# A change to a kernel

A Trainium2 kernel in raw Bass. Each change is traced through the code before it is run; then its result is given, and at the end why.

## The inputs

From the reference program:

~~~python
kernel_name = 'mk_seq_preln_d4_jaxref_r8_8fc7a2'
~~~

The reference program's inputs, by name, type and shape:

~~~text
L0_attn_x: float32 [4, 512, 128]
L0_attn_g1: float32 [128]
L0_attn_b1: float32 [128]
L0_attn_Wqkv_a: float32 [128, 384]
L0_attn_bqkv_a: float32 [384]
L0_attn_Wp_a: float32 [128, 128]
L0_attn_bp_a: float32 [128]
L0_attn_Wqkv_s: float32 [128, 384]
L0_attn_bqkv_s: float32 [384]
L0_attn_Wo_s: float32 [128, 128]
L0_attn_bo_s: float32 [128]
L0_attn_Wo: float32 [128, 128]
L0_attn_bo: float32 [128]
L0_attn_gm: float32 [128]
L0_attn_bm: float32 [128]
L0_attn_W1: float32 [128, 512]
L0_attn_b1m: float32 [512]
L0_attn_W2: float32 [512, 128]
L0_attn_b2m: float32 [128]
L0_ffn_gate_w: float32 [8, 128]
L0_ffn_experts_gate_up: float32 [8, 352, 128]
L0_ffn_experts_down: float32 [8, 128, 176]
L0_ffn_shared_gate_w: float32 [352, 128]
L0_ffn_shared_up_w: float32 [352, 128]
L0_ffn_shared_down_w: float32 [128, 352]
L0_ffn_shared_expert_gate_w: float32 [1, 128]
L1_attn_ln_g: float32 [128]
L1_attn_ln_b: float32 [128]
L1_attn_qkv_w: float32 [384, 128]
L1_attn_qkv_b: float32 [384]
L1_attn_gate_w: float32 [128, 128]
L1_attn_gate_b: float32 [128]
L1_attn_proj_w: float32 [128, 128]
L1_attn_proj_b: float32 [128]
L1_ffn_gate_w: float32 [16, 128]
L1_ffn_gate_bias: float32 [16]
L1_ffn_Wg: float32 [16, 64, 128]
L1_ffn_Wu: float32 [16, 64, 128]
L1_ffn_Wd: float32 [16, 128, 64]
L1_ffn_Ws_g: float32 [128, 128]
L1_ffn_Ws_u: float32 [128, 128]
L1_ffn_Ws_d: float32 [128, 128]
L2_attn_ln_w: float32 [128]
L2_attn_ln_b: float32 [128]
L2_attn_Wi: float32 [64, 128]
L2_attn_bi: float32 [64]
L2_attn_Wf: float32 [64, 128]
L2_attn_bf: float32 [64]
L2_attn_Wz: float32 [64, 128]
L2_attn_bz: float32 [64]
L2_attn_Wo: float32 [64, 128]
L2_attn_bo: float32 [64]
L2_attn_Wp: float32 [128, 64]
L2_attn_bp: float32 [128]
L2_ffn_W_fc: float32 [512, 128]
L2_ffn_W_proj: float32 [128, 512]
L3_attn_wq: float32 [128, 128]
L3_attn_bq: float32 [128]
L3_attn_wk: float32 [128, 128]
L3_attn_bk: float32 [128]
L3_attn_wv: float32 [128, 128]
L3_attn_bv: float32 [128]
L3_attn_wo: float32 [128, 128]
L3_attn_bo: float32 [128]
L3_ffn_router_w: float32 [128, 8]
L3_ffn_router_b: float32 [8]
L3_ffn_w1: float32 [8, 128, 512]
L3_ffn_b1: float32 [8, 512]
L3_ffn_gate: float32 [8, 512]
L3_ffn_w2: float32 [8, 512, 128]
L3_ffn_b2: float32 [8, 128]
L3_ffn_sw1: float32 [128, 256]
L3_ffn_sb1: float32 [256]
L3_ffn_sgate: float32 [256]
L3_ffn_sw2: float32 [256, 128]
L3_ffn_sb2: float32 [128]
L3_ffn_shared_weight: float32 []
L3_ffn_ln_g: float32 [128]
L3_ffn_ln_b: float32 [128]
~~~

## The kernel

This version passes the check below. Parts that the changes do not touch are left out, as marked.

~~~python
from contextlib import ExitStack
import numpy as np
import concourse.bass as bass
from concourse import mybir
F32 = mybir.dt.float32
BF16 = mybir.dt.bfloat16
ALU = mybir.AluOpType
ACT = mybir.ActivationFunctionType
AX = mybir.AxisListType
P = 128
B, L, D, H = 2, 512, 128, 16
E = D // H
NT = B * L // P
TPB = L // P
TOK = B * L
PASSES = 2
HALF = 512
VW = 32
PICK = 4 * E + 4
GROUPS = H // 4
SCALE = float(E) ** -0.5
NEG = -1e30
EPS = 1e-5
SPIKE_STEPS = 5
Q_PARTS = (0, 0, 1, 1, 0, 2)
K_PARTS = (0, 1, 0, 1, 2, 0)
STACK = 96
M_ROW = 96
MOE = {"L0": dict(blocks=14, experts=8, table=9, topk=2, glu=True),
# ... lines 30 to 77 left out
    nothing = np.full((P, P), NEG)
# ... lines 79 to 168 left out
    n0 = MOE["L0"]["blocks"] * P
    gu = g["L0_ffn_experts_gate_up"]
    gate = padded(np.concatenate([gu[:, :176].reshape(-1, D), g["L0_ffn_shared_gate_w"]], 0).T, n0)
# ... lines 172 to 175 left out
    gate = np.concatenate([g["L1_ffn_Wg"].reshape(-1, D), g["L1_ffn_Ws_g"]], 0).T
# ... lines 177 to 199 left out
    last = (n - 1) // 4
# ... lines 201 to 205 left out
def program(nc, T, at, shapes, stop=99):
    with ExitStack() as ctx, ExitStack() as ctx_loop:
        def sb(name, shape, dt=F32):
            return ctx.enter_context(nc.sbuf_tensor(name, shape, dt))
        sems = {}
        def S(name):
            if name not in sems:
                sems[name] = phase["sems"].enter_context(nc.semaphore(name.replace(".", "_")))
            return sems[name]
        ONCE = {n: ctx.enter_context(nc.semaphore(n)) for n in
                ("rows_in", "cf_in", "cb_in", "ones_in", "wall_L0", "wall_L1", "wall_L2", "wall_L3",
                 "zero_in", "v_ready", "half_ready", "stack_zero", "q_zero")}
        PS = ctx.enter_context(nc.psum_tensor("PS", [P, 8, 512], F32))
        X = sb("X", [P, NT, D])
        A = sb("A", [P, NT, D])
        A2 = sb("A2", [P, NT, D])
        AT = sb("AT", [P, TOK])
        NTT = sb("NTT", [P, TOK])
        T0 = sb("T0", [P, TOK])
        T1 = sb("T1", [P, TOK])
        T2 = sb("T2", [P, TOK])
        T3 = sb("T3", [P, TOK])
        OT = sb("OT", [P, TOK])
        QS = sb("QS", [P, H, TOK], BF16)
        KS = sb("KS", [P, H, TOK], BF16)
        V = sb("V", [P, NT, H, VW])
        BIG = sb("BIG", [P, GROUPS, TOK])
        PR = sb("PR", [P, 8, 512])
# ... lines 234 to 243 left out
        GM = sb("GM", [P, NT])
# ... lines 245 to 247 left out
        small = sb("small", [P, 8, NT])
        MX = sb("MX", [P, 2, 16])
        MXR = sb("MXR", [P, 2, 16])
        MP = sb("MP", [P, 2, 4, 3, 4], BF16)
        MR = sb("MR", [48, 512], BF16)
        CW = sb("CW", [P, NT, 17])
        CWR = sb("CWR", [P, NT, 17])
        CP = sb("CP", [P, NT, 3, 17], BF16)
        b1g = sb("b1g", [P, 34, 2])
        GB = sb("GB", [P, PER_EXPERT, 2])
        CE = sb("CE", [P, NT])
        zero = sb("zero", [1, 512], BF16)
        vec = sb("vec", [P, 4])
        def parts_of(which, i):
            n = 3 * which + i
            return BIG[:, n // 2, :].bitcast(BF16)[:, (n % 2) * TOK:(n % 2 + 1) * TOK]
        def w(layer, name, a=0, b=None):
            o, n, r = at[layer][name]
            return WALL[layer][0:r, o + a:o + (n if b is None else b)]
        def cf(name, a=0, b=None):
            o, n, r = at["cf"][name]
            return CF[:, o + a:o + (n if b is None else b)]
        def cb(name):
            o, n, r = at["cb"][name]
            return CB[:, o:o + n]
# ... lines 273 to 277 left out
        def half(h):
            return slice(HALF * h, HALF * (h + 1))
        def tile(t):
            return slice(P * t, P * (t + 1))
        def bank(i, n=1):
            return PS[:, i, :] if n == 1 else PS[:, i:i + n, :].rearrange("p a b -> p (a b)")
        def tok(buf):
            return buf[:, :].rearrange("p (t d) -> p t d", t=NT)
        def flat(buf):
            return buf[:, :, :].rearrange("p t d -> p (t d)")
        with nc.Block() as once:
            @once.sync
            def _(sp):
# ... lines 291 to 300 left out
            def _(v):
                v.memset(QS[:, :, :].rearrange("p h t -> p (h t)").bitcast(F32), 0.0).then_inc(ONCE["q_zero"], 1)
            @once.gpsimd
            def _(g):
# ... lines 305 to 309 left out
                g.memset(V[:, :, :, E], 1.0).then_inc(ONCE["v_ready"], 1)
        NORMS = {
# ... lines 312 to 315 left out
            "n1f": (X, False, [(A, AT, None)]),
            "n2": (X, True, [(A2, NTT, (w("L2", "ln_w"), w("L2", "ln_b")))]),
            "n2f": (X, False, [(A, AT, None)]),
# ... lines 319 to 325 stand in the diff
                if before:
                    before(hf)
                for t in range(TPB * hf, TPB * (hf + 1)):
                    v.bn_stats(stats[:, t, :], src[:, t, :]).then_inc(S("norm_stats"), 1)
                v.wait_ge(S("norm_stats"), NT * NORM_AT[k] + TPB * (hf + 1))
                for t in range(TPB * hf, TPB * (hf + 1)):
                    v.bn_aggr(moments[:, t, :], stats[:, t, :]).then_inc(S("norm_moments"), 1)
            def normed(dst, rstd, signal):
                for t in range(NT):
                    if t % TPB == 0:
                        v.wait_ge(S("norm_rstd"), 2 * NORM_AT[k] + t // TPB + 1)
                    v.tensor_scalar(dst[:, t, :], src[:, t, :], moments[:, t, 0:1], small[:, rstd, t:t + 1],
                                    ALU.subtract, ALU.mult).then_inc(S(k + signal), 1)
            if k == "n0":
                normed(A2, 5, "_second")
                normed(A, 1, "_first")
            else:
                if not second or len(turns) == 2:
# ... lines 344 to 355 stand in the diff
                    chain(g.tensor_scalar(small[:, 0, ts], var, EPS, None, ALU.add))
                if NORMS[k][1]:
                    chain(g.tensor_scalar(small[:, 4, ts], var, 1.0 + EPS, EPS * EPS, ALU.mult, ALU.add))
                if first:
                    last = g.tensor_tensor(small[:, 1, ts], small[:, 0, ts], small[:, 7, ts], ALU.pow)
# ... lines 361 to 492 stand in the diff
        def score_1(pe, a, n):
            pl = plan(a)
            G, u = divmod(n, pl["units"])
# ... lines 496 to 498 left out
            if a == "a":
                first = G % TPB == 0
                pe.matmul(bank(b), cb("ident"), cb("mask_q0" if first else "mask_q"), start=True, stop=True, skip_group_check=True)
                for j in range(2):
                    h = 2 * u + j
                    lo = 1 if first else 0
                    last = pe.matmul(PS[:, b, 256 * j + 128 * lo:256 * (j + 1)], QS[0:STACK, h, tile(G)],
                                     KS[0:STACK, h, P * (G - 1 + lo):P * (G + 1)], start=False, stop=True,
                                     skip_group_check=True)
# ... lines 508 to 513 left out
        def max_1(v, a, n):
            pl = plan(a)
# ... lines 516 to 523 left out
        def max_parts(v, a, G, link):
            pl = plan(a)
# ... lines 526 to 528 left out
            m, left = MX[:, G % 2, :], MXR[:, G % 2, :]
# ... lines 530 to 532 left out
            else:
                m, left = (y.rearrange("p (t h) -> p t h", t=4) for y in (m, left))
# ... lines 535 to 549 left out
                    last = pe.transpose(out[0:12, tile(t)], mp[:, 12 * t:12 * (t + 1)], cb("ident"))
# ... lines 551 to 567 left out
        def score_2(pe, a, n):
            pl = plan(a)
# ... lines 570 to 590 left out
        def exp_2(act, a, n):
            pl = plan(a)
# ... lines 593 to 596 left out
        def values(pe, a, i):
            pl = plan(a)
# ... lines 599 to 614 left out
            else:
                bt, g = divmod(G, GROUPS)
                for j in range(4):
                    last = pe.matmul(PS[32 * j:32 * j + 32, 6, :], V[:, TPB * bt + k, 4 * g + j, :],
                                     PR[:, (i * per + j) % 8, :], start=(k == 0), stop=(k == 3),
                                     tile_position=(0, 32 * j))
            last.then_inc(S(a + ".pv"), 1)
# ... lines 622 to 627 stand in the diff
                bt, g = divmod(G, GROUPS)
                i = act.activation(BIG[:, g, half(bt)], bank(6), ACT.Copy)
            i.then_inc(S(a + ".out"), 1)
        def steps(a):
            pl = plan(a)
            n, u = 8 * pl["units"], pl["units"]
            for s in range(-pl["lead"], n):
                one = s + pl["lead"]
                turn = one // u - 1 if one % u == 2 and one >= u and one // u <= 8 else None
# ... lines 637 to 646 stand in the diff
                    turn_max(pe, a, turn)
# ... lines 648 to 652 left out
        def scalar_softmax(act, a):
            pl = plan(a)
# ... lines 655 to 662 left out
        def vector_softmax(v, a, link):
            pl = plan(a)
            for n in range(8 * pl["units"]):
                max_1(v, a, n)
# ... lines 667 to 682 stand in the diff
                    h = 4 * g + j
                    last = pe.matmul(PS[:, i % 2, tile(j)], KS[0:STACK, h, tile(n)], QS[0:STACK, h, tile(n)],
# ... lines 685 to 718 left out
        def vector_linear(v, a):
# ... lines 720 to 726 stand in the diff
                if n % TPB < TPB - 1:
                    v.wait_ge(S(a + ".state"), n - n // TPB + 1)
                    if n >= 1:
                        v.wait_ge(S(a + ".pv"), GROUPS * n)
                    v.tensor_tensor(SM[:, (n + 1) % 2, :], bank(4), cf("block"), ALU.mult
                                    ).then_inc(S(a + ".state_in"), 1)
                for g in range(GROUPS):
# ... lines 734 to 737 left out
                    v.tensor_tensor(PR[:, i % 4, :].rearrange("p (j q) -> p j q", j=4),
# ... lines 739 to 745 stand in the diff
                               ACT.Copy).then_inc(S(a + ".out"), 1)
        def tensor_gather(pe, a):
            pe.wait_ge(S(a + ".out"), 8)
            for hf in range(2):
                for t in range(TPB):
                    for g in range(GROUPS):
                        last = pe.matmul(PS[:, 2 * hf + t // 2, (t % 2) * 4 * PICK + g * PICK:
                                            (t % 2) * 4 * PICK + (g + 1) * PICK],
                                         BIG[:, g, tile(TPB * hf + t)], cf("pick"), start=True, stop=True,
                                         skip_group_check=True)
# ... lines 756 to 759 left out
                    last = pe.transpose(PS[:, 4 + hf, tile(t)], T3[:, tile(TPB * hf + t)], cf("ident"))
# ... lines 761 to 782 left out
        def tensor_back(pe, name, bias, lhs, rhs, depth=1, ready=None):
            for hf in range(2):
# ... lines 785 to 788 left out
                for t in range(TPB):
                    for k in range(depth):
                        last = pe.matmul(PS[:, 4 + hf, tile(t)], lhs(k, TPB * hf + t), rhs(k, TPB * hf + t),
# ... lines 792 to 803 stand in the diff
            gu, dn, t3 = T["in" + m], T["down" + m], 3 * c["table"]
# ... lines 805 to 827 left out
        def tensor_router(pe, m):
# ... lines 829 to 835 stand in the diff
        def tensor_experts(pe, m):
            c = MOE[m]
            units, t3, E1 = 2 * c["blocks"], 3 * c["table"], c["table"]
            tensor_router(pe, m)
            for hf in range(2):
                pe.matmul(bank(6 if hf == 0 else 5), zero[:, 0:P], zero[:, :], start=True, stop=True,
                          skip_group_check=True)
# ... lines 843 to 851 left out
            def front(n, q):
                s = (q // 2) % 2
                hf = q % 2
                if q % 2 == 0:
                    if isinstance(n, int):
                        pe.wait_ge(S(f"{m}.gu{s}"), 32 * (n // 4 + 1))
                    else:
                        i4, _ = n_parts[0]
# ... lines 860 to 959 left out
                    last = pe.transpose(PS[0:E1, 2 + hf, tile(t)], CW[:, TPB * hf + t, 0:E1], cf("ident"))
# ... lines 961 to 1016 left out
        def rank_of(v, link, s, n, k, before, out, scratch, scratch2):
            G = s.shape[1]
# ... lines 1019 to 1049 left out
        def vector_route(v, m, link):
# ... lines 1051 to 1070 left out
                link(v.tensor_tensor(sfc, sc, w("L1", "router1_b").unsqueeze(1).to_broadcast([P, NT, 16]), ALU.add))
# ... lines 1072 to 1121 left out
            n3 = 3 * E1
            cp = CPV(m).rearrange("p t (a e) -> p t a e", a=3)
            cw, left = CW[:, :, 0:E1], CWR[:, :, 0:E1]
# ... lines 1125 to 1139 left out
        def vector_add_experts(v, m, link, hf):
            v.wait_ge(S(m + ".down"), 2 * MOE[m]["blocks"] - 1 + hf)
            ts = slice(TPB * hf, TPB * (hf + 1))
# ... lines 1143 to 1153 left out
        def end_phase():
            phase["block"].close()
            numbers = sorted(x.num for x in sems.values())
            assert numbers == list(range(numbers[0], numbers[0] + len(numbers)))
# ... lines 1158 to 1163 stand in the diff
            sp.dma_start(flat(X), T["x"][bass.ds(pass_ * P, P), :]).then_inc(S("x_in"), 16)
            sync_stacks(sp, "a")
# ... lines 1166 to 1174 left out
        def _(g):
            chain = Link(g, S("gpsimd_chain"))
# ... lines 1177 to 1181 left out
        def _(act):
# ... lines 1183 to 1192 left out
            for m in range(4):
                for hf in range(2):
                    act.wait_ge(S("mlp.up"), 2 * m + hf + 1)
                    act.activation(BIG[:, m, half(hf)], bank((2 * m + hf) % 4), ACT.Gelu,
                                   bias=w("L0", "b1m", m, m + 1)).then_inc(S("mlp.gelu"), 1)
# ... lines 1198 to 1212 left out
        def _(v):
# ... lines 1214 to 1222 left out
            link(v.tensor_scalar(flat(A2), bank(6, 2), w("L0", "bp_a"), None, ALU.add))
            vector_qk(v, "s", link)
            vector_linear(v, "s")
            vector_gather(v, "s", link)
# ... lines 1227 to 1236 stand in the diff
                v.wait_ge(ONCE["wall_L1"], 16)
                vector_norm(v, "n1", lambda hf: vector_add_experts(v, "L0", link, hf))
                vector_qk(v, "l", link)
# ... lines 1240 to 1246 stand in the diff
                    vector_add_experts(v, "L1", link, hf)
        @block.tensor
        def _(pe):
            pe.wait_ge(ONCE["cf_in"], 16)
            pe.wait_ge(ONCE["zero_in"], 1)
            tensor_norm(pe, "n0")
# ... lines 1253 to 1262 left out
            for hf in range(2):
                pe.wait_ge(S("s.ot"), hf + 1)
                pe.matmul(bank(6 + hf), w("L0", "Wo_s"), OT[:, half(hf)], start=True, stop=True
                          ).then_inc(S("s.proj"), 1)
# ... lines 1267 to 1273 stand in the diff
                    if n >= 4:
                        pe.wait_ge(S("mlp.gelu"), n - 3)
                    pe.matmul(bank(n % 4), w("L0", "W1", P * m, P * (m + 1)), T2[:, half(hf)],
                              start=True, stop=True).then_inc(S("mlp.up"), 1)
            pe.wait_ge(S("mlp.gelu"), 8)
# ... lines 1279 to 1281 left out
                tensor_norm(pe, "n0f")
                tensor_experts(pe, "L0")
            if stop > 2:
                tensor_norm(pe, "n1")
# ... lines 1286 to 1291 left out
                tensor_norm(pe, "n1f")
                tensor_experts(pe, "L1")
# ... lines 1294 to 1296 left out
        def _(sp):
# ... lines 1298 to 1305 left out
                             ).then_inc(S("out_done"), 16)
            sp.wait_ge(S("out_done"), 32)
# ... lines 1308 to 1331 stand in the diff
                    g.wait_ge(S("y_moments"), TPB * (hf + 1))
                    chain(g.tensor_scalar(small[:, 0, ts], moments[:, ts, 1], EPS, None, ALU.add))
# ... lines 1334 to 1336 left out
        def _(act):
            link = Link(act, S("scalar_chain"))
            if stop > 4:
                act.wait_ge(ONCE["wall_L2"], 16)
# ... lines 1341 to 1345 left out
                act.activation(T2[:, :], T2[:, :], ACT.Exp).then_inc(S("g.exp"), 1)
                act.wait_ge(S("g.c"), 1)
                act.activation(T3[:, half(1)], T3[:, half(0)], ACT.Tanh).then_inc(S("g.tanh"), 1)
            if stop > 5:
                scalar_norm(act, "n2f")
                for m in range(4):
                    for hf in range(2):
                        n = 2 * m + hf
                        act.wait_ge(S("spk.up"), n + 1)
# ... lines 1355 to 1363 stand in the diff
            if stop > 7:
                scalar_norm(act, "n3f")
# ... lines 1366 to 1368 left out
        def _(v):
            link = Link(v, S("vector_chain"))
            v.wait_ge(ONCE["wall_L3"], 16)
            v.tensor_tensor(b1g[:, :, 0], w("L3", "b1"), w("L3", "gate"), ALU.mult)
            v.tensor_copy(b1g[:, :, 1], w("L3", "gate")).then_inc(S("L3.b1g"), 1)
            if stop > 4:
# ... lines 1375 to 1386 left out
                v.tensor_tensor(T2[:, half(1)], lf, ms[:, 1:513], ALU.subtract).then_inc(S("g.arg"), 1)
# ... lines 1388 to 1390 left out
                v.tensor_tensor_scan(T3[:, half(0)], T2[:, half(1)], T2[:, half(0)], 0.0, ALU.mult, ALU.add
                                     ).then_inc(S("g.c"), 1)
# ... lines 1393 to 1399 stand in the diff
                                           in1=PR[:, n % 4, :], op0=ALU.max, op1=ALU.mult
                                           ).then_inc(S("spk.h"), 1)
                def spikes(hf):
                    v.wait_ge(S("spk.back"), hf + 1)
                    y, u = bank(4 + hf), T3[:, half(hf)]
                    m = [T0[:, half(hf)], T1[:, half(hf)]]
                    v.tensor_scalar(m[0], y, -1.0, None, ALU.mult).then_inc(S("spk.step"), 1)
                    v.wait_ge(S("spk.step"), SPIKE_STEPS * hf + 1)
                    for step in range(1, SPIKE_STEPS):
                        old, new = m[(step - 1) % 2], m[step % 2]
# ... lines 1410 to 1423 stand in the diff
            if stop > 6:
                v.wait_ge(ONCE["wall_L3"], 16)
                vector_norm(v, "n3", spikes)
                vector_qk(v, "f", link)
# ... lines 1428 to 1434 stand in the diff
                vector_experts_3(v, link)
                y = tok(T0)
                for hf in range(2):
                    v.wait_ge(S("L3.mixed"), 2 * L3_EXPERTS + hf + 1)
# ... lines 1439 to 1443 left out
                for hf in range(2):
                    v.wait_ge(S("y_rstd"), hf + 1)
                    for t in range(TPB * hf, TPB * (hf + 1)):
                        v.tensor_scalar(y[:, t, :], y[:, t, :], moments[:, t, 0:1], small[:, 1, t:t + 1],
                                        ALU.subtract, ALU.mult).then_inc(S("y_normed"), 1)
                    v.wait_ge(S("y_normed"), TPB * (hf + 1))
                    ts = slice(TPB * hf, TPB * (hf + 1))
                    scale = w("L3", "ln_g3").unsqueeze(1).to_broadcast([P, TPB, D])
                    link(v.tensor_tensor(y[:, ts, :], y[:, ts, :], scale, ALU.mult))
                    v.tensor_tensor(X[:, ts, :], X[:, ts, :], y[:, ts, :], ALU.add).then_inc(S("x_final"), 1)
            else:
                v.memset(vec[:, 3:4], 0.0).then_inc(S("x_final"), 2)
        @block.tensor
# ... lines 1457 to 1463 stand in the diff
                                         start=True, stop=True, tile_position=(0, 64 * b))
                    last.then_inc(S("g.proj"), 1)
                pe.wait_ge(S("g.h"), 1)
                tensor_back(pe, "g.back", "bp", lambda k, t: OT[64 * (t // TPB):64 * (t // TPB) + 64, tile(t % TPB)],
# ... lines 1468 to 1474 stand in the diff
                        pe.wait_ge(S("spk.h"), n - 3)
                    pe.matmul(bank(n % 4), w("L2", "W_fc", P * m, P * (m + 1)), AT[:, half(hf)],
                              start=True, stop=True).then_inc(S("spk.up"), 1)
# ... lines 1478 to 1485 stand in the diff
                tensor_back(pe, "f.back", "bo3", lambda k, t: OT[:, tile(t)], lambda k, t: w("L3", "wo"),
                            ready=lambda hf: pe.wait_ge(S("f.ot"), hf + 1))
            if stop > 7:
                tensor_norm(pe, "n3f")
                tensor_experts_3(pe)
        end_phase()
class Link:
    def __init__(self, eng, sem):
        self.eng, self.sem, self.n = eng, sem, 0
# ... lines 1495 to 1499 left out
def kernel(**inputs):
# ... lines 1501 to 1504 left out
    T = {n: nc.dram_tensor("in_" + n, a.shape, mybir.dt.from_np(a.dtype), kind="ExternalInput").ap()
         for n, a in arrays.items()}
    T = {n: ap.bitcast(BF16) if arrays[n].dtype == np.uint16 else ap for n, ap in T.items()}
    T["out"] = nc.dram_tensor("out", (PASSES * P, NT * D), F32, kind="ExternalOutput").ap()
# ... lines 1509 to 1512 left out
~~~

## The check

Each version is built for the chip and then run in the instruction-level simulator with its race detector on. The run must end, and the outputs must be finite and agree with the reference within bounds. A version can fail by a data race, a semaphore race, a deadlock, NaN or inf, wrong values, a read of memory that it has not written, or a refusal by the build. The simulator fills memory that was never written with NaN and refuses most reads of bytes that still belong to an earlier tile.

## Change 1, to the kernel above

~~~diff
--- before.py
+++ after.py
@@ -319,7 +319,12 @@
             "n3": (X, False, [(A, NTT, None)]),
             "n3f": (X, False, [(A, AT, None)]),
         }
-        NORM_AT = {k: i if i < 5 else i - 5 for i, k in enumerate(NORMS)}
+        PHASE_1 = ("n0", "n0m", "n0f", "n1", "n1f")
+        NORM_AT = {k: i if i < len(PHASE_1) else i - len(PHASE_1) for i, k in enumerate(NORMS)}
+        TURNED_AT = {k: 2 * sum(len(NORMS[j][2]) for j in NORMS if NORM_AT[j] < NORM_AT[k] and
+                                (j in PHASE_1) == (k in PHASE_1)) for k in NORMS}
+        def wait_norm(eng, k, n):
+            eng.wait_ge(S("norm_in"), TURNED_AT[k] + n)
         def vector_norm(v, k, before=None):
             src, second, turns = NORMS[k]
             for hf in range(2):
@@ -344,12 +349,10 @@
                     normed(tok(T1) if k == "n0m" else A, 1, "_first")
                 if second:
                     normed(A2, 5, "_second")
-        def gpsimd_norm(g, k, chain, before=None):
+        def gpsimd_norm(g, k, chain):
             first = not NORMS[k][1] or k != "n2"
             for hf in range(2):
                 ts = slice(TPB * hf, TPB * (hf + 1))
-                if before:
-                    before(hf)
                 g.wait_ge(S("norm_moments"), NT * NORM_AT[k] + TPB * (hf + 1))
                 var = moments[:, ts, 1]
                 if first:
@@ -361,132 +364,171 @@
                 if NORMS[k][1]:
                     last = g.tensor_tensor(small[:, 5, ts], small[:, 4, ts], small[:, 7, ts], ALU.pow)
                 last.then_inc(S("norm_rstd"), 1)
-        def tensor_norm(pe, k):
+        def tensor_norm(pe, k, before=None):
             for s, (src, _, affine) in enumerate(NORMS[k][2]):
                 for hf in range(2):
+                    if before:
+                        before(hf)
                     pe.wait_ge(S(k + ("_second" if src is A2 else "_first")), TPB * (hf + 1))
                     for t in range(TPB):
                         last = pe.transpose(PS[:, 2 * s + hf, tile(t)], src[:, TPB * hf + t, :], cf("ident"))
-                    last.then_inc(S(k + "_turned"), 1)
-        def scalar_norm(act, k):
+                    last.then_inc(S("norm_turned"), 1)
+        def scalar_norm(act, k, before=None):
             for s, (_, dst, affine) in enumerate(NORMS[k][2]):
                 for hf in range(2):
-                    act.wait_ge(S(k + "_turned"), 2 * s + hf + 1)
+                    if before:
+                        before(hf)
+                    act.wait_ge(S("norm_turned"), TURNED_AT[k] + 2 * s + hf + 1)
                     if affine is None:
                         i = act.activation(dst[:, half(hf)], bank(2 * s + hf), ACT.Copy)
                     else:
                         i = act.activation(dst[:, half(hf)], bank(2 * s + hf), ACT.Identity,
                                            bias=affine[1], scale=affine[0])
-                    i.then_inc(S(k + "_in"), 1)
+                    i.then_inc(S("norm_in"), 1)
         LAYER = {"a": "L0", "s": "L0", "l": "L1", "f": "L3"}
         FROM = {"a": "n0", "s": "n0", "l": "n1", "f": "n3"}
         LINEAR = {"s": (SCALE, 1.0, 1e-4, 1e-6), "l": (None, None, 0.0, 1e-5)}
         def tensor_qkv(pe, a):
             lay = LAYER[a]
-            pe.wait_ge(S(FROM[a] + "_in"), 4 if a == "l" else 2)
             pe.wait_ge(ONCE["wall_" + lay], 16)
             if a == "a":
                 pe.wait_ge(ONCE["rows_in"], 16)
             if a == "s":
                 pe.wait_ge(S("a.ot"), 2)
-            for i, m in enumerate(("_wq", "_wk")):
+            if a == "l":
                 for hf in range(2):
+                    wait_norm(pe, "n1", hf + 1)
+                    pe.matmul(bank(4 + hf), w(lay, "gate_w"), AT[:, half(hf)], start=True, stop=True
+                              ).then_inc(S("l.gate"), 1)
+            def heads(hf):
+                wait_norm(pe, FROM[a], hf + (3 if a == "l" else 1))
+                for i, m in enumerate(("_wq", "_wk")):
                     pe.matmul(bank(2 * i + hf), w(lay, a + m), NTT[:, half(hf)], start=True, stop=True
                               ).then_inc(S(a + ".qk"), 1)
-            if a == "l":
-                for hf in range(2):
-                    pe.matmul(bank(4 + hf), w(lay, "gate_w"), AT[:, half(hf)], start=True, stop=True
-                              ).then_inc(S("l.gate"), 1)
-                pe.wait_ge(S("l.gate_sig"), 1)
-                for t in range(NT):
-                    last = pe.matmul(PS[:, 6, t:t + 1], T2[:, tile(t)], cf("ones"), start=(t == 0), stop=True,
-                                     skip_group_check=True)
+            def gate_mean(hf):
+                pe.wait_ge(S("l.gate_sig"), hf + 1)
+                for t in range(TPB):
+                    last = pe.matmul(PS[:, 6 + hf, t:t + 1], T2[:, tile(TPB * hf + t)], cf("ones"),
+                                     start=(t == 0), stop=True, skip_group_check=True)
                 last.then_inc(S("l.gate_mean"), 1)
-                pe.wait_ge(S("l.gate_inverse"), 1)
-                for hf in range(2):
-                    for t in range(TPB):
-                        last = pe.transpose(PS[:, 6 + hf, tile(t)], GM[:, TPB * hf + t:TPB * hf + t + 1]
-                                            .to_broadcast([P, P]), cf("ident"))
-                    last.then_inc(S("l.gate_row"), 1)
-            for hf in range(2):
+            def gate_row(hf):
+                pe.wait_ge(S("l.gate_inverse"), hf + 1)
+                for t in range(TPB):
+                    last = pe.transpose(PS[:, 6 + hf, tile(t)], GM[:, TPB * hf + t:TPB * hf + t + 1]
+                                        .to_broadcast([P, P]), cf("ident"))
+                last.then_inc(S("l.gate_row"), 1)
+            def values_of(hf):
                 pe.matmul(bank(4 + hf), row("ones"), row4(a + "_bv"), start=True, stop=True, skip_group_check=True)
                 for t in range(TPB):
                     last = pe.matmul(PS[:, 4 + hf, tile(t)], NTT[:, tile(TPB * hf + t)], w(lay, a + "_wv"),
                                      start=False, stop=True, skip_group_check=True)
                 last.then_inc(S(a + ".v"), 1)
-        def vector_v(v, a):
-            for hf in range(2):
-                v.wait_ge(S(a + ".v"), hf + 1)
-                if a == "a":
-                    v.wait_ge(ONCE["v_ready"], 2)
-                v.tensor_copy(V[:, TPB * hf:TPB * (hf + 1), :, 0:E],
-                              bank(4 + hf).rearrange("p (t h e) -> p t h e", t=TPB, h=H)
-                              ).then_inc(S(a + ".v_in"), 1)
+            if a == "l":
+                heads(0)
+                gate_mean(0)
+                heads(1)
+                gate_mean(1)
+                gate_row(0)
+                values_of(0)
+                gate_row(1)
+                values_of(1)
+            else:
+                for hf in range(2):
+                    heads(hf)
+                    values_of(hf)
+        def vector_v(v, a, hf):
+            v.wait_ge(S(a + ".v"), hf + 1)
+            if a == "a":
+                v.wait_ge(ONCE["v_ready"], 2)
+            v.tensor_copy(V[:, TPB * hf:TPB * (hf + 1), :, 0:E],
+                          bank(4 + hf).rearrange("p (t h e) -> p t h e", t=TPB, h=H)
+                          ).then_inc(S(a + ".v_in"), 1)
         def scalar_qk(act, a):
             lay = LAYER[a]
-            if a in "af":
-                for i, (dst, bias) in enumerate(((T0, "_bq"), (T1, "_bk"))):
-                    act.wait_ge(S(a + ".qk"), 2 * i + 2)
-                    act.activation(dst[:, :], bank(2 * i, 2), ACT.Identity, bias=w(lay, a + bias)
-                                   ).then_inc(S(a + ".f"), 1)
-            else:
-                if a == "l":
-                    act.wait_ge(S("l.gate"), 2)
-                    act.activation(T2[:, :], bank(4, 2), ACT.Sigmoid, bias=w("L1", "gate_b")
+            if a == "l":
+                for hf in range(2):
+                    act.wait_ge(S("l.gate"), hf + 1)
+                    act.activation(T2[:, half(hf)], bank(4 + hf), ACT.Sigmoid, bias=w("L1", "gate_b")
                                    ).then_inc(S("l.gate_sig"), 1)
+            for hf in range(2):
                 for i, dst in enumerate((T0, T1)):
-                    act.wait_ge(S(a + ".z"), i + 1)
-                    act.activation((T2 if i == 0 else T3)[:, :], dst[:, :], ACT.Exp).then_inc(S(a + ".e"), 1)
-            for i, dst in enumerate((T0, T1)):
-                act.wait_ge(S(a + ".f"), i + 1)
-                act.activation(parts_of(i, 0), dst[:, :], ACT.Copy).then_inc(S(a + ".p0"), 1)
-            for i in range(2):
-                act.wait_ge(S(a + ".r"), i + 1)
-                act.activation(parts_of(i, 1), (T2, T3)[i][:, :], ACT.Copy).then_inc(S(a + ".p1"), 1)
+                    n, dst, e, src = 2 * hf + i, dst[:, half(hf)], (T2, T3)[i][:, half(hf)], bank(2 * i + hf)
+                    bias = w(lay, a + ("_bq", "_bk")[i])
+                    if a == "l":
+                        act.wait_ge(S("l.z"), n + 1)
+                        act.activation(e, dst, ACT.Exp).then_inc(S("l.e"), 1)
+                        act.wait_ge(S("l.e"), n + 1)
+                        act.activation(dst, dst, ACT.Relu).then_inc(S("l.relu"), 1)
+                    elif a == "s":
+                        act.wait_ge(S("s.qk"), n + 1)
+                        if i == 0:
+                            act.wait_ge(S("s.bias"), 1)
+                            bias = vec[:, 2:3]
+                        act.activation(e, src, ACT.Exp, bias=bias, scale=SCALE if i == 0 else 1.0
+                                       ).then_inc(S("s.e"), 1)
+                        act.activation(dst, src, ACT.Relu, bias=bias, scale=SCALE if i == 0 else 1.0
+                                       ).then_inc(S("s.relu"), 1)
+                    else:
+                        act.wait_ge(S(a + ".qk"), n + 1)
+                        act.activation(dst, src, ACT.Identity, bias=bias).then_inc(S(a + ".f"), 1)
+                        act.activation(parts_of(i, 0)[:, half(hf)], src, ACT.Identity, bias=bias
+                                       ).then_inc(S(a + ".p0"), 1)
+                if a in LINEAR:
+                    for i, dst in enumerate((T0, T1)):
+                        act.wait_ge(S(a + ".f"), 2 * hf + i + 1)
+                        act.activation(parts_of(i, 0)[:, half(hf)], dst[:, half(hf)], ACT.Copy
+                                       ).then_inc(S(a + ".p0"), 1)
+                for i in range(2):
+                    act.wait_ge(S(a + ".r"), 2 * hf + i + 1)
+                    act.activation(parts_of(i, 1)[:, half(hf)], (T2, T3)[i][:, half(hf)], ACT.Copy
+                                   ).then_inc(S(a + ".p1"), 1)
         def vector_qk(v, a, link):
             lay = LAYER[a]
-            if a in LINEAR:
-                sq, sk, plus, _ = LINEAR[a]
+            if a == "s":
+                v.tensor_scalar(vec[:, 2:3], w("L0", "s_bq"), SCALE, None, ALU.mult).then_inc(S("s.bias"), 1)
+            for hf in range(2):
+                hs, ts = half(hf), slice(TPB * hf, TPB * (hf + 1))
                 if a == "l":
-                    v.wait_ge(S("l.gate_mean"), 1)
-                    link(v.tensor_scalar(GM[:, :], PS[:, 6, 0:NT], EPS, None, ALU.add))
-                    v.reciprocal(GM[:, :], GM[:, :]).then_inc(S("l.gate_inverse"), 1)
-                    v.wait_ge(S("l.gate_row"), 2)
-                    link(v.tensor_tensor(T3[:, :], bank(6, 2), T2[:, :], ALU.mult))
-                for i, (dst, bias, s) in enumerate(((T0, "_bq", sq), (T1, "_bk", sk))):
-                    v.wait_ge(S(a + ".qk"), 2 * i + 2)
-                    if a == "l":
-                        z = v.scalar_tensor_tensor(out=dst[:, :], in0=bank(2 * i, 2), scalar=w(lay, a + bias),
-                                                   in1=T3[:, :], op0=ALU.add, op1=ALU.mult)
-                    else:
-                        z = v.tensor_scalar(dst[:, :], bank(2 * i, 2), w(lay, a + bias), s, ALU.add, ALU.mult)
-                    z.then_inc(S(a + ".z"), 1)
-                for i, dst in enumerate((T0, T1)):
-                    e = (T2, T3)[i]
-                    v.wait_ge(S(a + ".e"), i + 1)
-                    link(v.tensor_scalar(e[:, :], e[:, :], 1.0, plus, ALU.min, ALU.add))
-                    v.scalar_tensor_tensor(out=dst[:, :], in0=dst[:, :], scalar=0.0, in1=e[:, :],
-                                           op0=ALU.max, op1=ALU.add).then_inc(S(a + ".f"), 1)
-                v.wait_ge(S(a + ".f"), 2)
-            for i, (src, left) in enumerate(((T0, T2), (T1, T3))):
-                v.wait_ge(S(a + ".p0"), i + 1)
-                v.tensor_tensor(left[:, :], src[:, :], parts_of(i, 0), ALU.subtract).then_inc(S(a + ".r"), 1)
-            vector_v(v, a)
-            for i, left in enumerate((T2, T3)):
-                v.wait_ge(S(a + ".p1"), i + 1)
-                v.tensor_tensor(parts_of(i, 2), left[:, :], parts_of(i, 1), ALU.subtract
-                                ).then_inc(S(a + ".p2"), 1)
+                    v.wait_ge(S("l.gate_mean"), hf + 1)
+                    link(v.tensor_scalar(GM[:, ts], PS[:, 6 + hf, 0:TPB], EPS, None, ALU.add))
+                    v.reciprocal(GM[:, ts], GM[:, ts]).then_inc(S("l.gate_inverse"), 1)
+                    v.wait_ge(S("l.gate_row"), hf + 1)
+                    link(v.tensor_tensor(T3[:, hs], bank(6 + hf), T2[:, hs], ALU.mult))
+                    for i, (dst, bias) in enumerate(((T0, "_bq"), (T1, "_bk"))):
+                        v.wait_ge(S("l.qk"), 2 * hf + i + 1)
+                        v.scalar_tensor_tensor(out=dst[:, hs], in0=bank(2 * i + hf), scalar=w(lay, a + bias),
+                                               in1=T3[:, hs], op0=ALU.add, op1=ALU.mult).then_inc(S("l.z"), 1)
+                if a in LINEAR:
+                    for i, dst in enumerate((T0, T1)):
+                        e = (T2, T3)[i][:, hs]
+                        if a == "s":
+                            v.wait_ge(S("s.e"), 2 * hf + i + 1)
+                            link(v.tensor_scalar(e, e, 1.0, LINEAR[a][2], ALU.min, ALU.add))
+                        v.wait_ge(S(a + ".relu"), 2 * hf + i + 1)
+                        v.scalar_tensor_tensor(out=dst[:, hs], in0=e, scalar=1.0 + LINEAR[a][2], in1=dst[:, hs],
+                                               op0=ALU.min, op1=ALU.add).then_inc(S(a + ".f"), 1)
+                    v.wait_ge(S(a + ".f"), 2 * hf + 2)
+                for i, (src, left) in enumerate(((T0, T2), (T1, T3))):
+                    v.wait_ge(S(a + ".p0"), 2 * hf + i + 1)
+                    v.tensor_tensor(left[:, hs], src[:, hs], parts_of(i, 0)[:, hs], ALU.subtract
+                                    ).then_inc(S(a + ".r"), 1)
+                vector_v(v, a, hf)
+                for i, left in enumerate((T2, T3)):
+                    v.wait_ge(S(a + ".p1"), 2 * hf + i + 1)
+                    v.tensor_tensor(parts_of(i, 2)[:, hs], left[:, hs], parts_of(i, 1)[:, hs], ALU.subtract
+                                    ).then_inc(S(a + ".p2"), 1)
+        STACK_DMAS = 16 * (len(Q_PARTS) + len(K_PARTS))
         def sync_stacks(sp, a):
             sp.wait_ge(ONCE["stack_zero"], 1)
             sp.wait_ge(ONCE["q_zero"], 1)
-            for part in range(3):
-                for i, (dst, groups) in enumerate(((QS, Q_PARTS), (KS, K_PARTS))):
-                    sp.wait_ge(S(a + f".p{part}"), i + 1)
-                    for g, p in enumerate(groups):
-                        if p == part:
-                            sp.dma_start(dst[E * g:E * (g + 1), :, :], parts_of(i, part)
-                                         ).then_inc(S(a + ".stacked"), 16)
-        STACK_DMAS = 16 * (len(Q_PARTS) + len(K_PARTS))
+            for hf in range(2):
+                for part in range(3):
+                    for i, (dst, groups) in enumerate(((QS, Q_PARTS), (KS, K_PARTS))):
+                        sp.wait_ge(S(a + f".p{part}"), 2 * hf + i + 1)
+                        for g, p in enumerate(groups):
+                            if p == part:
+                                sp.dma_start(dst[E * g:E * (g + 1), :, half(hf)], parts_of(i, part)[:, half(hf)]
+                                             ).then_inc(S(a + f".stacked{hf}"), 16)
         def plan(a):
             u = 8 if a == "a" else 16
             return dict(units=u, per=2 if a == "a" else 4, lead=u + u // 2)
@@ -622,6 +664,9 @@
         def copy_out(act, a, G):
             pl = plan(a)
             act.wait_ge(S(a + ".pv"), (G + 1) * (pl["units"] // pl["per"]))
+            if G == 0:
+                act.wait_ge(S(a + ".stacked0"), STACK_DMAS)
+                act.wait_ge(S(a + ".stacked1"), STACK_DMAS)
             if a == "a":
                 i = act.activation(BIG[:, :, tile(G)], bank(6).rearrange("p (g q) -> p g q", g=GROUPS), ACT.Copy)
             else:
@@ -637,10 +682,12 @@
                 yield s, (one if one < n else None), turn
         def tensor_softmax(pe, a):
             pl = plan(a)
-            pe.wait_ge(S(a + ".stacked"), STACK_DMAS)
+            pe.wait_ge(S(a + ".stacked0"), STACK_DMAS)
             pe.wait_ge(ONCE["ones_in"], 16)
             pe.wait_ge(ONCE["cb_in"], 16)
             for s, one, turn in steps(a):
+                if one == 4 * pl["units"]:
+                    pe.wait_ge(S(a + ".stacked1"), STACK_DMAS)
                 if one is not None:
                     score_1(pe, a, one)
                 if turn is not None:
@@ -667,16 +714,18 @@
                 if n % pl["units"] == pl["units"] - 1:
                     max_parts(v, a, n // pl["units"], link)
         def tensor_linear(pe, a):
-            pe.wait_ge(S(a + ".f"), 2)
             pe.wait_ge(S(a + ".v_in"), 2)
             for hf in range(2):
+                pe.wait_ge(S(a + ".f"), 2 * hf + 2)
                 for t in range(TPB):
                     last = pe.transpose(PS[:, 4 + hf, tile(t)], T1[:, tile(TPB * hf + t)], cf("ident"))
                 last.then_inc(S(a + ".k_turned"), 1)
             pe.wait_ge(S(a + ".k_in"), 2)
-            pe.wait_ge(S(a + ".stacked"), STACK_DMAS)
+            pe.wait_ge(S(a + ".stacked0"), STACK_DMAS)
             def products(n, g):
                 i = GROUPS * n + g
+                if i == GROUPS * TPB:
+                    pe.wait_ge(S(a + ".stacked1"), STACK_DMAS)
                 if i >= 2:
                     pe.wait_ge(S(a + ".masked"), i - 1)
                 for j in range(4):
@@ -720,7 +769,7 @@
             for hf in range(2):
                 v.wait_ge(S(a + ".k_turned"), hf + 1)
                 if hf == 0:
-                    v.wait_ge(S(a + ".p2"), 2)
+                    v.wait_ge(S(a + ".p2"), 4)
                 v.tensor_copy(T2[:, half(hf)], bank(4 + hf)).then_inc(S(a + ".k_in"), 1)
             mask = cf("causal").unsqueeze(1).to_broadcast([P, 4, P])
             for n in range(NT):
@@ -739,7 +788,8 @@
                                     bank(i % 2).rearrange("p (j q) -> p j q", j=4), mask, ALU.mult
                                     ).then_inc(S(a + ".masked"), 1)
         def scalar_linear(act, a):
-            act.wait_ge(S(a + ".stacked"), STACK_DMAS)
+            act.wait_ge(S(a + ".stacked0"), STACK_DMAS)
+            act.wait_ge(S(a + ".stacked1"), STACK_DMAS)
             for n in range(NT):
                 act.wait_ge(S(a + ".pv"), GROUPS * (n + 1))
                 act.activation(BIG[:, :, tile(n)], bank(2 + n % 2).rearrange("p (g q) -> p g q", g=GROUPS),
@@ -792,12 +842,11 @@
                                          start=(not bias and t == 0 and k == 0), stop=True,
                                          skip_group_check=True)
                 last.then_inc(S(name), 1)
-        def vector_back(v, name, dst, other, done, hf):
+        def vector_back(v, name, dst, other, link, hf):
             v.wait_ge(S(name), hf + 1)
             ts = slice(TPB * hf, TPB * (hf + 1))
-            v.tensor_tensor(dst[:, ts, :], bank(4 + hf).rearrange("p (t d) -> p t d", t=TPB),
-                            other[:, ts, :], ALU.add).then_inc(S(done), 1)
-            v.wait_ge(S(done), hf + 1)
+            link(v.tensor_tensor(dst[:, ts, :], bank(4 + hf).rearrange("p (t d) -> p t d", t=TPB),
+                                 other[:, ts, :], ALU.add))
         FFN = {"L0": "n0f", "L1": "n1f", "L3": "n3f"}
         def sync_experts(sp, m):
             c = MOE[m]
@@ -829,7 +878,7 @@
             NR = {"L0": 9, "L1": 16, "L3": 8}[m]
             for t in range(NT):
                 if t % TPB == 0:
-                    pe.wait_ge(S(FFN[m] + "_in"), t // TPB + 1)
+                    wait_norm(pe, FFN[m], t // TPB + 1)
                 last = pe.matmul(PS[:, 7, 32 * t:32 * t + NR], AT[:, tile(t)], w(m, "router" + m[1]),
                                  start=(t == 0), stop=True, skip_group_check=True)
             last.then_inc(S(m + ".logits"), 1)
@@ -1158,6 +1207,8 @@
             nc.all_engine_barrier(sems_to_clear=range(numbers[0], numbers[-1] + 1))
             phase["sems"].close()
             sems.clear()
+        def SPIKES(n):
+            return PR[:, 6 + n % 2, :].bitcast(BF16)[:, HALF * (n // 2 % 2):HALF * (n // 2 % 2 + 1)]
         block = begin_phase()
         @block.sync
         def _(sp):
@@ -1227,10 +1278,10 @@
             v.wait_ge(S("s.proj"), 2)
             v.scalar_tensor_tensor(out=flat(A2), in0=bank(6, 2), scalar=w("L0", "bo_s"), in1=flat(A2),
                                    op0=ALU.add, op1=ALU.add).then_inc(S("s.sum"), 1)
-            vector_norm(v, "n0m", lambda hf: vector_back(v, "mixed", tok(T0), A, "x1", hf))
+            vector_norm(v, "n0m", lambda hf: vector_back(v, "mixed", tok(T0), A, link, hf))
             link(v.tensor_tensor(flat(X), flat(X), T0[:, :], ALU.add))
             if stop > 1:
-                vector_norm(v, "n0f", lambda hf: vector_back(v, "mlp.back", X, X, "mlp.done", hf))
+                vector_norm(v, "n0f", lambda hf: vector_back(v, "mlp.back", X, X, link, hf))
                 vector_route(v, "L0", link)
                 vector_experts(v, "L0", link)
             if stop > 2:
@@ -1240,7 +1291,7 @@
                 vector_linear(v, "l")
                 vector_gather(v, "l", link)
             if stop > 3:
-                vector_norm(v, "n1f", lambda hf: vector_back(v, "l.back", X, X, "l.done", hf))
+                vector_norm(v, "n1f", lambda hf: vector_back(v, "l.back", X, X, link, hf))
                 vector_route(v, "L1", link)
                 vector_experts(v, "L1", link)
                 for hf in range(2):
@@ -1267,7 +1318,7 @@
             pe.wait_ge(S("s.sum"), 1)
             tensor_back(pe, "mixed", "bo", lambda k, t: flat(A2)[:, tile(t)], lambda k, t: w("L0", "Wo"))
             tensor_norm(pe, "n0m")
-            pe.wait_ge(S("n0m_in"), 2)
+            wait_norm(pe, "n0m", 2)
             for m in range(4):
                 for hf in range(2):
                     n = 2 * m + hf
@@ -1308,24 +1359,9 @@
         @block.gpsimd
         def _(g):
             chain = Link(g, S("gpsimd_chain"))
-            def count(hf):
-                spiked = OT[:, half(hf)]
-                for step in range(SPIKE_STEPS):
-                    m, n = (T0, T1)[step % 2][:, half(hf)], T2[:, half(hf)]
-                    g.wait_ge(S("spk.step"), SPIKE_STEPS * hf + step + 1)
-                    if step == 0:
-                        i = g.tensor_scalar(n, m, -1.0, None, ALU.is_lt)
-                    else:
-                        g.wait_ge(S("spk.counted"), SPIKE_STEPS * hf + step)
-                        chain(g.tensor_scalar(spiked, m, -1.0, None, ALU.is_lt))
-                        i = g.tensor_tensor(n, n, spiked, ALU.add)
-                    i.then_inc(S("spk.counted"), 1)
             for i, k in enumerate(("n2", "n2f", "n3", "n3f")):
                 if stop > i + 4:
-                    gpsimd_norm(g, k, chain, count if k == "n3" else None)
-            if stop == 6:
-                count(0)
-                count(1)
+                    gpsimd_norm(g, k, chain)
             if stop > 7:
                 for hf in range(2):
                     ts = slice(TPB * hf, TPB * (hf + 1))
@@ -1355,9 +1391,25 @@
                         if n >= 4:
                             act.wait_ge(S("spk.h"), n - 3)
                         act.activation(PR[:, n % 4, :], bank(n % 4), ACT.Relu).then_inc(S("spk.relu"), 1)
+            def spiked(hf):
+                for step in range(SPIKE_STEPS):
+                    n = SPIKE_STEPS * hf + step
+                    sign = PR[:, 4 + n % 2, :]
+                    act.wait_ge(S("spk.step"), n + 1)
+                    if n >= 2:
+                        act.wait_ge(S("spk.spiked"), n - 1)
+                    act.activation(sign, (T0, T1)[step % 2][:, half(hf)], ACT.Sign, scale=-0.5,
+                                   bias=small[:, 7, 0:1]).then_inc(S("spk.sign"), 1)
+                    act.wait_ge(S("spk.sign"), n + 1)
+                    if n >= 4:
+                        act.wait_ge(S("spk.counted"), n - 3)
+                    act.activation(SPIKES(n), sign, ACT.Relu).then_inc(S("spk.spiked"), 1)
+            if stop == 6:
+                spiked(0)
+                spiked(1)
             if stop > 6:
                 act.wait_ge(ONCE["wall_L3"], 16)
-                scalar_norm(act, "n3")
+                scalar_norm(act, "n3", spiked)
                 scalar_qk(act, "f")
                 scalar_softmax(act, "f")
                 scalar_gather(act, "f")
@@ -1393,7 +1445,7 @@
                 v.wait_ge(S("g.tanh"), 1)
                 v.tensor_tensor(OT[:, half(0)], T1[:, half(1)], T3[:, half(1)], ALU.mult).then_inc(S("g.h"), 1)
             if stop > 5:
-                vector_norm(v, "n2f", lambda hf: vector_back(v, "g.back", X, X, "g.done", hf))
+                vector_norm(v, "n2f", lambda hf: vector_back(v, "g.back", X, X, link, hf))
                 for n in range(8):
                     v.wait_ge(S("spk.relu"), n + 1)
                     v.scalar_tensor_tensor(out=BIG[:, n // 2, half(n % 2)], in0=bank(n % 4), scalar=0.0,
@@ -1410,14 +1462,15 @@
                         link(v.scalar_tensor_tensor(out=u, in0=old, scalar=0.9, in1=y,
                                                     op0=ALU.mult, op1=ALU.subtract))
                         if step >= 2:
-                            v.wait_ge(S("spk.counted"), SPIKE_STEPS * hf + step - 1)
+                            v.wait_ge(S("spk.sign"), SPIKE_STEPS * hf + step - 1)
                         v.scalar_tensor_tensor(out=new, in0=old, scalar=-1.0, in1=u,
                                                op0=ALU.is_lt, op1=ALU.add).then_inc(S("spk.step"), 1)
                         v.wait_ge(S("spk.step"), SPIKE_STEPS * hf + step + 1)
                     v.wait_ge(S("spk.counted"), SPIKE_STEPS * (hf + 1))
                     ts = slice(TPB * hf, TPB * (hf + 1))
-                    link(v.scalar_tensor_tensor(out=X[:, ts, :], in0=tok(T2)[:, ts, :], scalar=1.0 / SPIKE_STEPS,
-                                                in1=X[:, ts, :], op0=ALU.mult, op1=ALU.add))
+                    link(v.scalar_tensor_tensor(out=X[:, ts, :], in0=bank(6 + hf).rearrange("p (t d) -> p t d", t=TPB),
+                                                scalar=1.0 / SPIKE_STEPS, in1=X[:, ts, :],
+                                                op0=ALU.mult, op1=ALU.add))
                 if stop == 6:
                     spikes(0)
                     spikes(1)
@@ -1428,7 +1481,7 @@
                 vector_softmax(v, "f", link)
                 vector_gather(v, "f", link)
             if stop > 7:
-                vector_norm(v, "n3f", lambda hf: vector_back(v, "f.back", X, X, "f.done", hf))
+                vector_norm(v, "n3f", lambda hf: vector_back(v, "f.back", X, X, link, hf))
                 vector_route(v, "L3", link)
                 shift = w("L3", "ln_b3").unsqueeze(1).to_broadcast([P, NT, D])
                 link(v.tensor_tensor(X[:, :, :], X[:, :, :], shift, ALU.add))
@@ -1457,7 +1510,7 @@
         def _(pe):
             if stop > 4:
                 tensor_norm(pe, "n2")
-                pe.wait_ge(S("n2_in"), 2)
+                wait_norm(pe, "n2", 2)
                 for i, m in enumerate(("Wi", "Wf", "Wz", "Wo")):
                     for b in range(B):
                         last = pe.matmul(PS[64 * b:64 * b + 64, i, :], w("L2", m), NTT[:, half(b)],
@@ -1468,7 +1521,7 @@
                             lambda k, t: w("L2", "Wp")[64 * (t // TPB):64 * (t // TPB) + 64, :])
             if stop > 5:
                 tensor_norm(pe, "n2f")
-                pe.wait_ge(S("n2f_in"), 2)
+                wait_norm(pe, "n2f", 2)
                 for n in range(8):
                     m, hf = divmod(n, 2)
                     if n >= 4:
@@ -1478,8 +1531,17 @@
                 pe.wait_ge(S("spk.h"), 8)
                 tensor_back(pe, "spk.back", None, lambda k, t: BIG[:, k, tile(t)],
                             lambda k, t: w("L2", "W_proj", P * k, P * (k + 1)), depth=4)
+            def counted(hf):
+                for step in range(SPIKE_STEPS):
+                    n = SPIKE_STEPS * hf + step
+                    pe.wait_ge(S("spk.spiked"), n + 1)
+                    pe.matmul(bank(6 + hf), cb("ident"), SPIKES(n), start=(step == 0), stop=True,
+                              skip_group_check=True).then_inc(S("spk.counted"), 1)
+            if stop == 6:
+                counted(0)
+                counted(1)
             if stop > 6:
-                tensor_norm(pe, "n3")
+                tensor_norm(pe, "n3", counted)
                 tensor_qkv(pe, "f")
                 tensor_softmax(pe, "f")
                 tensor_gather(pe, "f")
~~~

### Trace

1. The diff in order.
 - Norms: `NORM_AT` is rewritten and `TURNED_AT` and `wait_norm` are added. The per-norm `_turned`/`_in` semaphores become `norm_turned`/`norm_in`. `tensor_norm` and `scalar_norm` gain `before`; `gpsimd_norm` loses it.
 - qkv: `tensor_qkv`, `scalar_qk`, `vector_qk` and `vector_v` work by halves, on banks 0-7, T0-T3, GM, `vec[:, 2:3]` and BIG parts.
 - Stacks: `.stacked` splits into `.stacked0` and `.stacked1`, with new waits in `copy_out`, softmax and linear.
 - Back: `vector_back` uses `link` in place of a named semaphore.
 - Spikes: the GpSimd `count` goes. ScalarE `spiked` (Sign, Relu into PR 4-7) and TensorE `counted` (identity matmul into bank 6 + hf) replace it, hung on norm n3.

2. `NORM_AT`: `PHASE_1` has 5 names, so `len(PHASE_1)` equals the old 5. For the second phase, n2, n2f, n3 and n3f have one turn each in the printed table, so `TURNED_AT` gives 0, 2, 4, 6. Both engines issue norms in that order, and `norm_turned` rises by one per half. For n3, ScalarE waits for 4 + 0 + hf + 1 = 5, then 6. The counts agree.

3. Gate path for "l". Can bank 6 be written while VectorE reads it? `gate_mean(0)` writes `PS[:, 6, 0:4]`. VectorE reads it after `l.gate_mean` >= 1, then increments `l.gate_inverse`. `gate_row(0)` rewrites bank 6 only after `l.gate_inverse` >= 1, and the reciprocal follows the linked add that read the bank. Half 1 is the same on bank 7. `values_of(0)` writes bank 4, last read by the Sigmoid behind `l.gate_sig` >= 1, on which `gate_mean(0)` waited. The Trainium skill says two engines on one bank and quadrant at once collide; here the semaphores separate them.

4. T2 and T3 in "l". The Exp for i = 0 overwrites T2 (the gate) after `l.z` >= 1, whose producer follows the linked `T3 = bank * T2`. The Exp for i = 1 overwrites T3 after `l.z` >= 2, so both readers of T3 are complete. The in-place Relu waits on `l.e` >= n + 1. VectorE's `.f` waits on `l.relu` >= n + 1, which comes after Exp. Ordered.

5. "s": `vec[:, 2:3]` is written by VectorE with `s.bias` and read by ScalarE after `s.bias` >= 1. Exp and Relu read the same bank on one engine. The value min(min(e,1) + plus, 1 + plus) + relu equals the old expression, so no value changes.

6. Stack counts: `STACK_DMAS` is 16 * 12 = 192, and per half all 12 copies increment `.stacked{hf}`, so 192 is the full count. Softmax admits G = 4 only at `one == 4 * units`, and linear at i = 16, where tile 4 of half 1 begins. `copy_out` waits for both before writing BIG over the parts. Part waits run 2*hf + i + 1 up to 4, and `p2` >= 4 matches the 4 increments. Closed.

7. Spike operands. `sign = Sign(-0.5*m + small[:, 7, 0:1])`. Column 7 is the exponent of the `pow` norm, so -0.5 by its use (its write is left out); the sign is positive exactly when m < -1. Relu yields 0 or 1, exact in bf16. `SPIKES(n)` takes four slots: rows 6 and 7, two halves each. Slot reuse at n = 4 waits `spk.counted` >= 1, the reader of n = 0. `sign` reuse at n = 2 waits `spk.spiked` >= 1. VectorE overwrites `m[step % 2]` after `spk.sign` >= 5*hf + step - 1, the sign that read step - 2. Data ordering holds.

8. Is the order of blocking waits in n3 satisfiable? The three queues:
 - VectorE, `vector_norm(v, "n3", spikes)`: the loop `for hf in range(2)` holds `before(hf)`, `bn_stats` and `bn_aggr`. `def normed` stands at the loop's own indentation, and its calls come after the loop. So VectorE runs spikes(0), stats 0, spikes(1), stats 1, and only then `normed`, the sole code that increments `S(k + signal)`, here `n3_first`.
 - TensorE, `tensor_norm(pe, "n3", counted)`: hf = 0 runs `counted(0)`, then `pe.wait_ge(S("n3_first"), 4)`. `counted(1)` is issued only at hf = 1.
 - ScalarE, `scalar_norm(act, "n3", spiked)`: hf = 0 runs `spiked(0)`, then waits `norm_turned` >= 5. `spiked(1)` comes after it.

9. Values by hand. Half 0: VectorE raises `spk.step` to 5, ScalarE raises `spk.sign` and `spk.spiked` to 5, TensorE raises `spk.counted` to 5. VectorE passes `spk.counted` >= 5, updates X and finishes stats 0. It enters spikes(1), with `spk.back` already at 2 since `tensor_back` ran both halves. Step 0 brings `spk.step` to 6 and step 1 to 7. At step 2 it waits `spk.sign` >= 5 + 2 - 1 = 6. The sixth increment belongs to `spiked(1)`, n = 5.

10. Can ScalarE reach n = 5? It stands at `norm_turned` >= 5. n2 and n2f left that at 4, and the fifth increment is the n3 half-0 transpose. TensorE stands before that transpose at `n3_first` >= 4, still 0, because `normed` follows spikes(1). VectorE waits on ScalarE, ScalarE on TensorE, TensorE on VectorE.

11. Does another line break the ring? GpSimd raises `norm_rstd` for half 0 from `norm_moments`, but this only feeds `normed`, which VectorE has not reached. The `stop == 6` branches call both halves in a row, yet the full program takes `stop > 6`. The old GpSimd `count(1)` depended on neither the transposes nor `n3_first`, so the removed block was free of this wait.

12. Forecast. The reworked qkv, stack and bank accesses traced above are ordered by printed waits, and the Sign, Relu and matmul operands are legal for their memories (ScalarE SBUF to SBUF, TensorE SBUF to PSUM). The second phase should stop on every schedule in norm n3, with `spk.sign` at 5, `norm_turned` at 4 and `n3_first` at 0. A certain deadlock outranks any possible race in the left-out lines.

Verdict before the run: it deadlocks (chance of passing: 3 in 100).

### Result

The version failed with a data race.

~~~text
PsumBankConflict: PSUM bank conflict (core 0): PE WRITE(PS) and the earlier Activation READ(PS) both use PSUM bank 1, partitions 0-31, and nothing orders them: the earlier instruction is Activation instruction #10 and engine PE is only synchronized with Activation instructions through #8.
Prior Instruction I-448 : ACT Activation out=[dt.bfloat16@BIG_set+512:[[8192, 128], [1, 512]]] in=[dt.float32@PS_set+512:[[4096, 128], [1, 512]], dt.float32@wall_L0_set+384:[[2199, 128], [1, 1]], 1, 0] func=ActivationFunctionType.Identity  update:S[a_p0]++1
Current Instruction I-2034 :  PE Matmult out=[dt.float32@PS_set+512:[[4096, 128], [1, 512]]] in=[dt.bfloat16@CB_set+640:[[2176, 128], [1, 512]], dt.bfloat16@CB_set:[[2176, 128], [1, 128]]] start_tensor_calc=True stop_tensor_calc=True tile_size=(128, 128) tile_position=(0, 0) 
~~~

## Trying a fix

The message has TensorE write bank 1 while Activation #10, I-448, update `a_p0`, may still read it. That is the half-1 `parts_of(0, 0)` copy, whose source is `bank(2 * i + hf)` with i = 0, hf = 1. Before the change, `.stacked` held TensorE until both halves had been read. Now `tensor_softmax` starts on `.stacked0`, which covers only half 0; `.stacked1` comes at G = 4, after scores reuse the banks. `vector_v` on half 1 (bank 5) is likewise not covered by `.stacked0`. TensorE must await four `.p0` and two `.v_in`; awaiting `.stacked1` would undo the split. `tensor_linear` is covered by `.f` at 4 and `.v_in` at 2. Separately, steps 8 to 10 show the n3 ring; both spike halves must precede that norm's waits on ScalarE and TensorE.

~~~diff
--- before.py
+++ after.py
@@ -683,4 +683,6 @@
         def tensor_softmax(pe, a):
             pl = plan(a)
+            pe.wait_ge(S(a + ".p0"), 4)
+            pe.wait_ge(S(a + ".v_in"), 2)
             pe.wait_ge(S(a + ".stacked0"), STACK_DMAS)
             pe.wait_ge(ONCE["ones_in"], 16)
@@ -1405,10 +1407,10 @@
                         act.wait_ge(S("spk.counted"), n - 3)
                     act.activation(SPIKES(n), sign, ACT.Relu).then_inc(S("spk.spiked"), 1)
-            if stop == 6:
+            if stop > 5:
                 spiked(0)
                 spiked(1)
             if stop > 6:
                 act.wait_ge(ONCE["wall_L3"], 16)
-                scalar_norm(act, "n3", spiked)
+                scalar_norm(act, "n3")
                 scalar_qk(act, "f")
                 scalar_softmax(act, "f")
@@ -1538,9 +1540,9 @@
                     pe.matmul(bank(6 + hf), cb("ident"), SPIKES(n), start=(step == 0), stop=True,
                               skip_group_check=True).then_inc(S("spk.counted"), 1)
-            if stop == 6:
+            if stop > 5:
                 counted(0)
                 counted(1)
             if stop > 6:
-                tensor_norm(pe, "n3", counted)
+                tensor_norm(pe, "n3")
                 tensor_qkv(pe, "f")
                 tensor_softmax(pe, "f")
~~~

The fourth `.p0` follows every ScalarE read of banks 0 to 3, and the second `.v_in` follows VectorE's read of bank 5. Neither producer waits for softmax, so no ring forms. In n3, `spiked(1)` and `counted(1)` now run before the waits on `norm_turned` and `n3_first`, so `spk.sign` and `spk.counted` can reach 10. The remaining risk is a hidden race in left-out lines, such as other uses of banks 6 and 7 or of `PR`. Chance of passing: 77 in 100.

The patched version passed the check.

The pass confirms that the patch cures the race and leaves no deadlock in the simulator; the patched version was not run on a chip. The message bears out the `.p0` wait. The `.v_in` half of "TensorE must await four `.p0` and two `.v_in`" rests on left-out lines: no printed softmax line writes bank 5, so that wait may order more than is needed. Half 0's scores now wait for half 1's V copies too, an overlap given up. No run tested the n3 hunk alone.

## Why change 1 failed

A producer's wait must also cover the readers of the banks that it overwrites. The single `.stacked` wait did that for all tokens. The Trainium skill's PSUM page makes ScalarE a strict FIFO, so its last copy vouches for its earlier reads. The same page says a TensorE write meeting a ScalarE read in one bank and quadrant raises `PSUM_COLLISION` and spoils the read. The chip is thus exposed too, though timing may hide it there (not run).

For norm n3 the rule is that no engine may block on a result whose producer first needs that engine's later work.

The trace in hindsight. Step 6 went wrong. It checked that 192 is the full count and that G = 4 waits for `.stacked1`, which protects the QS and KS operands, then wrote "Closed". It assumed that the half-0 stacks also free the score banks. Setting `bank(2 * i + hf)` at `hf = 1` beside `pe.wait_ge(S(a + ".stacked0"), STACK_DMAS)` shows that banks 1 and 3 may still be unread. Step 3 tested bank reuse, but only for the gate. Step 12 therefore claimed too much in calling the stack and bank accesses ordered. It was also wrong that the deadlock outranks any race: the first phase runs before norm n3, and the race there was what the check reported.

The ring in steps 8 to 11 holds on the printed lines. It lies in the second phase, behind the race, so no run shows it. The patched version lacks it: `spiked` and `counted` run for both halves before the norm, and the `before` parameters of `tensor_norm` and `scalar_norm` are left unused.

To carry over. When one completion wait is split into halves, list everything the old wait ordered, including reads of PSUM banks that the consumer reuses as output, and check that some wait still orders each of them before the first access that conflicts with it.
